# A change to a kernel

A Trainium2 kernel in Tile. Each change is traced through the code before it is run; then its result is given, and at the end why.

## The inputs

From the reference program:

~~~python
kernel_name = 'mk_gnn_preln_d1_gnn_r8_884bc8'
~~~

The reference program's inputs, by name, type and shape:

~~~text
x: float32 [12500, 128]
src: int32 [400000]
dst: int32 [400000]
edge_attr_32: float32 [400000, 32]
edge_weight1: float32 [400000, 1]
node_vec1: float32 [12500, 1]
L0_gnn_w_src: float32 [128, 128]
L0_gnn_b_src: float32 [128]
L0_gnn_w_dst: float32 [128, 128]
L0_gnn_fc_w1: float32 [32, 64]
L0_gnn_fc_b1: float32 [64]
L0_gnn_fc_w2: float32 [64, 64]
L0_gnn_fc_b2: float32 [64]
L0_gnn_fc_w3: float32 [64, 128]
L0_gnn_fc_b3: float32 [128]
L0_gnn_w_sep: float32 [128, 256]
L0_gnn_b_sep: float32 [256]
L0_gnn_alpha_dot: float32 [1, 8, 16]
L0_gnn_w_proj: float32 [128, 128]
L0_gnn_b_proj: float32 [128]
~~~

## The kernel

This version passes the check below. Parts that the changes do not touch are left out, as marked.

~~~python
from contextlib import ExitStack
import numpy as np
import concourse.bass as bass
import concourse.tile as tile
from concourse import mybir
from concourse.bass import ds
from concourse.masks import make_identity
from concourse._compat import with_exitstack
F32 = mybir.dt.float32
BF16 = mybir.dt.bfloat16
I32 = mybir.dt.int32
AF = mybir.ActivationFunctionType
ALU = mybir.AluOpType
AX = mybir.AxisListType
PSUM = bass.MemoryType.PSUM
DRAM = bass.MemoryType.DRAM
P = 128
C = 128
H = 8
RAD = 32
BANK = 512
FC = 64
ROW = C + H
RESTART = -(2.0**126)
SKIP = 2.0**20
LN_EPS = 1e-5
RP = 125
TPI = 125
SORT_T = 25
CH = 4
GRP = 16
T = 125
TS = 4
SEC = T * TS
W = 64
PR = 2 * SEC
MP = 8
MQ = 2 * MP
LAG = 13
@with_exitstack
def gnn_kernel(ctx: ExitStack, tc: tile.TileContext, a: dict, out: bass.AP):
    nc = tc.nc
    x, src, dst = a["x"], a["src"], a["dst"]
    ea, ew = a["edge_attr_32"], a["edge_weight1"]
    N, E = x.shape[0], src.shape[0]
    NB = -(-N // P)
    NT = E // P
    RC = E // RP
    NS = E // SEC
    NP = E // PR
    NM = NP // MP
    assert NT * P == E and RC * RP == E and NT % TPI == 0 and NT % SORT_T == 0
    assert NB <= P and N < SKIP and NP * PR == E and NM * MP == NP
    dram = ctx.enter_context(tc.tile_pool(name="dram", bufs=1, space=DRAM))
    const = ctx.enter_context(tc.tile_pool(name="const", bufs=1))
    t_src = dram.tile([N, C], F32, name="t_src")
    t_dst = dram.tile([N + W, C], F32, name="t_dst")
    agg = dram.tile([N + W, ROW], F32, name="agg")
    xb = dram.tile([N, C], F32, name="xb")
    win = dram.tile([NS * W, ROW], F32, name="win")
    ends_d = dram.tile([1, 2 * NS + 2], I32, name="ends_d")
    max_d = dram.tile([H, 2 * NS], F32, name="max_d")
    sc_d = [dram.tile([MP // 2, P, SEC], F32, name=f"sc_d{i}") for i in range(2)]
    dstp = dram.tile([E + 2, 1], I32, name="dstp")
    same = dram.tile([1, E + 1], BF16, name="same")
    src_s = dram.tile([E, 1], I32, name="src_s")
    ew_s = dram.tile([E, 1], F32, name="ew_s")
    ea_s = dram.tile([E, RAD], F32, name="ea_s")
    NF = N // P
    tail = N - NF * P
    assert NB == NF + 1
    XG = 14
# ... lines 73 to 76 left out
    Q = len(quads)
    def rows(t):
        return P if t < NF else tail
    def blocks(t0, t1):
        return [(P, t0, min(t1, NF))] * (t0 < NF) + [(tail, NF, NB)] * (t1 > NF)
    ident = const.tile([P, P], F32, name="ident")
    make_identity(nc, ident)
    eps = const.tile([P, 1], F32, name="eps")
    nc.vector.memset(eps, LN_EPS)
    ones = const.tile([P, P], F32, name="ones")
    nc.vector.memset(ones, 1.0)
    carry = const.tile([P, 3, 1], F32, name="carry")
    nc.vector.memset(carry, 0.0)
    bad = const.tile([1, 1], I32, name="bad")
    lane = const.tile([P, P], F32, name="lane")
    nc.gpsimd.iota(lane, pattern=[[1, P]], base=0, channel_multiplier=0,
                   allow_small_or_imprecise_dtypes=True)
    part = const.tile([P, 1], F32, name="part")
# ... lines 95 to 98 left out
    z = const.tile([RP, zc * ROW], F32, name="z")
    nc.gpsimd.memset(z, 0.0)
    base = const.tile([1, 2, NP], I32, name="base")
    dst_h = dst.rearrange("(k f e) -> f k e", f=2, e=SEC)
    def zero(i):
        av = agg[0:N, :].rearrange("(p t) c -> p (t c)", p=RP)
        nc.sync.dma_start(out=av[:, i * zc * ROW:(i + 1) * zc * ROW], in_=z)
        if i == 0:
            nc.sync.dma_start(out=agg[N:N + W, :], in_=z[:W, 0:ROW])
    NZ = N // RP // zc
    def mark():
        with tc.tile_pool(name="mark", bufs=1) as mp:
            cur = mp.tile([RP, RC], I32, name="cur")
            prev = mp.tile([RP, RC], I32, name="prev")
            nc.sync.dma_start(out=cur, in_=dstp[1:E + 1, :].rearrange("(p c) o -> p (c o)", p=RP))
            nc.sync.dma_start(out=prev, in_=dstp[0:E, :].rearrange("(p c) o -> p (c o)", p=RP))
            sm = mp.tile([RP, RC], BF16, name="sm")
            nc.vector.tensor_tensor(sm, prev, cur, op=ALU.not_equal)
            nc.vector.tensor_scalar(sm, sm, RESTART, None, op0=ALU.mult)
            nc.sync.dma_start(out=same[:, 0:E].rearrange("o (p c) -> (o p) c", p=RP), in_=sm)
    with tc.tile_pool(name="node", bufs=2) as np_, tc.tile_pool(name="node1", bufs=1) as n1, \
            tc.tile_pool(name="node_ps", bufs=2, space=PSUM) as nps, tc.manual_schedule():
        x_all = n1.tile([P, NB, C], F32, name="x_all")
        w_nodes = n1.tile([P, 2, C], F32, name="w_nodes")
        nc.scalar.dma_start(out=w_nodes[:, 0, :], in_=a["w_src"])
        nc.scalar.dma_start(out=w_nodes[:, 1, :], in_=a["w_dst"])
        for t0, t1 in groups:
            nc.sync.dma_start(out=x_all[:, t0:t1, :], in_=x_v[:, t0:t1, :])
        nc.sync.dma_start(out=x_all[:tail, NF, :], in_=x[NF * P:, :])
        w1b = const.tile([P, P], F32, name="w1b")
        nc.vector.memset(w1b, 0.0)
        w2b = const.tile([P, P], F32, name="w2b")
        w3b = const.tile([P, C], F32, name="w3b")
        b12 = const.tile([P, 2], F32, name="b12")
        CC = E // P
        cur = n1.tile([P, CC + 1], I32, name="cur")
        nc.vector.memset(cur[0:1, 0:1], -1)
        ends = n1.tile([100, 8, 2], I32, name="ends")
        eb = n1.tile([P, NS, 2], I32, name="eb")
        wt = {name: const.tile(shape, F32, name="c_" + name) for name, shape in (
# ... lines 139 to 142 left out
        def load_targets():
            nc.sync.dma_start(out=cur[:, 1:CC + 1], in_=dst.rearrange("(p c) -> p c", p=P))
            at = dst[CC - 1:CC]
            with nc.allow_non_contiguous_dma(reason="single targets"):
                nc.sync.dma_start(out=cur[1:P, 0:1], in_=bass.AP(at.tensor, at.offset, [[CC, P - 1], [1, 1]]))
                for f in range(2):
                    nc.sync.dma_start(out=base[:, f, :], in_=dst_h[f:f + 1, :, 0])
                at = dst[0:1]
                nc.sync.dma_start(out=ends, in_=bass.AP(
                    at.tensor, at.offset, [[8 * SEC, 100], [SEC, 8], [SEC - 1, 2]]))
# ... lines 153 to 170 left out
        mv = n1.tile([P, NB, 2], F32, name="mv")
        nc.vector.memset(mv, 1.0)
        rstd = n1.tile([P, NB], F32, name="rstd")
        shift = n1.tile([P, NB], F32, name="shift")
        hs, hTs = {}, {}
        G = 8
        def stats(t0, t1):
            for t in range(t0, t1):
                n = rows(t)
                st = np_.tile([P, nc.vector.BN_STATS_DIM], F32, name="st", bufs=4)
                nc.vector.bn_stats(st[:n], x_all[:n, t, :])
                nc.vector.bn_aggr(mv[:n, t, :], st[:n])
            s = slice(t0, t1)
            nc.scalar.activation(rstd[:, s], mv[:, s, 1], AF.Sqrt, bias=eps, scale=1.0)
            nc.vector.reciprocal(rstd[:, s], rstd[:, s])
            nc.vector.scalar_tensor_tensor(shift[:, s], mv[:, s, 0], -1.0, rstd[:, s],
                                           op0=ALU.mult, op1=ALU.mult)
        def norm(i):
            t0, t1 = quads[i]
            hs[i] = np_.tile([P, 4, C], F32, name="h", bufs=3)
            for t in range(t0, t1):
                n = rows(t)
                nc.scalar.activation(hs[i][:n, t - t0, :], x_all[:n, t, :], AF.Relu,
                                     bias=shift[:n, t:t + 1], scale=rstd[:n, t:t + 1])
        def turn(i):
            t0, t1 = quads[i]
            h = hs.pop(i)
            pt = nps.tile([P, 4, P], F32, name="pt")
            for t in range(t0, t1):
                n = rows(t)
                nc.tensor.transpose(pt[:, t - t0, :n], h[:n, t - t0, :], ident[:n, :n])
            hTs[i] = np_.tile([P, 4, P], F32, name="hT", bufs=3)
            w = (t1 - t0 - 1) * P + rows(t1 - 1)
            nc.vector.tensor_copy(hTs[i].rearrange("p u n -> p (u n)")[:, :w],
                                  pt.rearrange("p u n -> p (u n)")[:, :w])
        def products(i):
            t0, t1 = quads[i]
            hT = hTs.pop(i)
            ms = np_.tile([P, 2, 4, C], F32, name="ms", bufs=6)
            for v0 in range(t0, t1, 2):
                vs = range(v0, min(v0 + 2, t1))
                pm = nps.tile([P, 2, 2, C], F32, name="pm", bufs=4)
# ... lines 213 to 228 left out
        def fits():
            gt = n1.tile([P, CC], BF16, name="gt")
            nc.vector.tensor_tensor(gt, cur[:, 0:CC], cur[:, 1:CC + 1], op=ALU.is_gt)
            cnt = n1.tile([P, 2], F32, name="cnt")
            nc.vector.memset(cnt, 0.0)
            nc.vector.tensor_reduce(cnt[:, 0:1], gt, AX.X, ALU.add)
            span = n1.tile([100, 8], F32, name="span")
# ... lines 236 to 238 left out
            tot = nps.tile([1, 1], F32, name="tot", bufs=1)
# ... lines 240 to 244 left out
            none = n1.tile([1, 2], I32, name="none")
# ... lines 246 to 251 left out
        w_score = const.tile([C, C], F32, name="w_score")
        w_s = const.tile([C, 32], F32, name="w_s")
        b_s = const.tile([P, 1], F32, name="b_s")
        tgt = const.tile([P, NP], F32, name="tgt")
        far = const.tile([P, NS], BF16, name="far")
        v_out = const.tile([P, C], F32, name="v_out")
        def cuts():
            sm = n1.tile([P, CC], BF16, name="sm")
# ... lines 260 to 266 left out
            bvb = n1.tile([C, P], F32, name="bvb")
            nc.vector.tensor_copy(bvb, b_v.to_broadcast([C, P]))
            pv = nps.tile([P, 4, P], F32, name="pt")
            nc.tensor.matmul(pv[:, 0, :], bvb, w_proj, start=True, stop=True)
            nc.vector.tensor_copy(v_out, pv[:, 0, :])
            pb = nps.tile([P, 1], F32, name="pb", bufs=1)
# ... lines 273 to 302 left out
    def edges(src_r, ew_r, ea_t, key):
# ... lines 304 to 306 left out
        with tc.tile_pool(name=f"idx_{key}", bufs=1) as ip, \
                tc.tile_pool(name=f"ld_{key}", bufs=3) as lp, \
                tc.tile_pool(name=f"gt_{key}", bufs=6) as gp, \
                tc.tile_pool(name=f"sb_{key}", bufs=2) as sp, \
                tc.tile_pool(name=f"ps_{key}", bufs=2, space=PSUM) as pp, \
                tc.For_i(0, NT // TPI, 1, name=f"edges_{key}") as it:
            rows = ip.tile([TPI, 4, P], F32, name="rows")
            ri = ip.tile([TPI, 3, P], I32, name="ri")
# ... lines 315 to 319 left out
            go_on = ip.tile([TPI, P], F32, name="go_on")
# ... lines 321 to 323 left out
            cps = pp.tile([P, 4, P], F32, name="mlp")
            for k in range(4):
                nc.tensor.transpose(cps[:, k, :TPI], rows[:, k, :], ident[:TPI, :TPI])
            idx = ip.tile([P, 3, TPI], I32, name="idx")
            nc.vector.tensor_copy(idx, cps[:, 0:3, :TPI])
            wcol = ip.tile([P, TPI], F32, name="wcol")
            nc.vector.tensor_copy(wcol, cps[:, 3, :TPI])
            loaded = {}
            def loads(g):
                t0, n = g * GRP, min(GRP, TPI - g * GRP)
                e_t = lp.tile([P, GRP, RAD], F32, name="e_t")
                nc.sync.dma_start(out=e_t[:, :n, :], in_=ea_t[:, ds(it * TPI + t0, n), :])
                s_t = lp.tile([P, GRP * P], BF16, name="s_t")
                nc.scalar.dma_start(
                    out=s_t[:, :n * P],
                    in_=same[0:1, ds(it * (TPI * P) + t0 * P, n * P)].to_broadcast([P, n * P]))
                loaded[g] = (e_t, s_t)
            gathered = {}
            def gather(c):
                t0, n = chunks[c]
                gs = gp.tile([P, CH, C], F32, name="gs")
                gd = gp.tile([P, CH, C], F32, name="gd")
                for j in range(n):
                    for k, (g, table) in enumerate(((gs, t_src), (gd, t_dst))):
                        nc.gpsimd.indirect_dma_start(
                            out=g[:, j, :], out_offset=None, in_=table[:, :],
                            in_offset=bass.IndirectOffsetOnAxis(ap=idx[:, k, t0 + j:t0 + j + 1], axis=0))
                gathered[c] = (gs, gd)
            fronts = {}
            def front(c):
# ... lines 354 to 358 left out
                pe = pp.tile([RAD, CH * P], F32, name="mlp")
                for j in range(n):
                    nc.tensor.transpose(pe[:, j * P:(j + 1) * P], e_t[:, o + j, :], ident)
                eT = sp.tile([RAD, CH * P], F32, name="eT")
                nc.scalar.copy(eT[:, :w], pe[:, :w])
                p1 = pp.tile([FC, CH * P], F32, name="mlp")
                nc.tensor.matmul(p1[:, :w], w1, eT[:, :w], start=True, stop=True)
                h1 = sp.tile([FC, CH * P], F32, name="h1")
                nc.scalar.activation(h1[:, :w], p1[:, :w], AF.Silu, bias=b1, scale=1.0)
                dg = sp.tile([P, CH, P], F32, name="dg")
# ... lines 369 to 371 left out
                pm = pp.tile([P, CH * P], F32, name="msg")
# ... lines 373 to 377 left out
                p2 = pp.tile([FC, CH * P], F32, name="mlp")
                nc.tensor.matmul(p2[:, :w], w2, h1[:, :w], start=True, stop=True)
                h2 = sp.tile([FC, CH * P], F32, name="h2")
                nc.scalar.activation(h2[:, :w], p2[:, :w], AF.Silu, bias=b2, scale=1.0)
                p3 = pp.tile([C, CH * P], F32, name="mlp")
                nc.tensor.matmul(p3[:, :w], w3, h2[:, :w], start=True, stop=True)
                rad = sp.tile([C, CH * P], F32, name="rad")
                nc.scalar.activation(rad[:, :w], p3[:, :w], AF.Identity, bias=b3, scale=1.0)
                mT = sp.tile([C, CH * P], F32, name="mT", bufs=4)
                nc.vector.tensor_mul(mT[:, :w], pm[:, :w], rad[:, :w])
                pa = pp.tile([C, CH * P], F32, name="msg")
                nc.tensor.matmul(pa[:, :w], w_a, mT[:, :w], start=True, stop=True)
                al = sp.tile([C, CH * P], F32, name="al", bufs=4)
                nc.scalar.activation(al[:, :w], pa[:, :w], AF.Identity, bias=b_a, scale=1.0)
                sl = sp.tile([C, CH * P], F32, name="sl")
# ... lines 393 to 397 left out
            def scores(c):
# ... lines 399 to 403 left out
                S = pp.tile([C, CH * P], F32, name="sv")
                nc.tensor.matmul(S[:, :w], w_score, al[:, :w], start=True, stop=True)
                X = sp.tile([C, 3, CH * P + 1], F32, name="X", bufs=5)
# ... lines 407 to 413 left out
                ex = sp.tile([C, 2, CH * P], F32, name="ex", bufs=4)
# ... lines 415 to 421 left out
            def sums(c):
# ... lines 423 to 425 left out
                V = pp.tile([C, CH * P], F32, name="sv")
                nc.tensor.matmul(V[:, :w], w_v, mT[:, :w], start=True, stop=True)
                wv = sp.tile([C, CH * P], F32, name="wv")
# ... lines 429 to 440 left out
            def send(c):
                t0, n = chunks[c]
                X = states[c][0]
                ob = sp.tile([P, CH, ROW], F32, name="ob", bufs=3)
                for j0 in range(0, n, 2):
                    m = min(2, n - j0)
                    po = pp.tile([P, 2, ROW], F32, name="po")
# ... lines 448 to 460 left out
            NC = len(chunks)
# ... lines 462 to 485 left out
    def sort():
# ... lines 487 to 490 left out
        T = SORT_T
        with tc.tile_pool(name="so1", bufs=1) as k1, tc.tile_pool(name="so2", bufs=2) as k2, \
                tc.tile_pool(name="so_ps", bufs=1, space=PSUM) as kp:
            lane = k1.tile([P, P], F32, name="lane")
            nc.gpsimd.iota(lane, pattern=[[1, P]], base=0, channel_multiplier=0,
                           allow_small_or_imprecise_dtypes=True)
            part = k1.tile([P, 1], F32, name="part")
            nc.gpsimd.iota(part, pattern=[[0, 1]], base=0, channel_multiplier=1,
                           allow_small_or_imprecise_dtypes=True)
            below = k1.tile([P, P], F32, name="below")
            nc.vector.tensor_scalar(below, lane, part, None, op0=ALU.is_lt)
            above = k1.tile([P, P], F32, name="above")
            nc.vector.tensor_scalar(above, lane, part, None, op0=ALU.is_gt)
            place = k1.tile([P, NB], F32, name="place")
            nc.vector.memset(place, 0.0)
            def columns(it, more):
                ri = k2.tile([T, 2, P], I32, name="ri")
                nc.sync.dma_start(out=ri[:, 0, :], in_=dst_r[ds(it * T, T), :])
                lh = k2.tile([T, 2, P], I32, name="lh")
                nc.vector.tensor_scalar(lh[:, 0, :], ri[:, 0, :], P - 1, None, op0=ALU.bitwise_and)
                nc.vector.tensor_scalar(lh[:, 1, :], ri[:, 0, :], 7, None, op0=ALU.logical_shift_right)
                rows = k2.tile([T, 5, P], F32, name="rows")
                nc.vector.tensor_copy(rows[:, 0:2, :], lh)
                k = 2
                if more:
                    nc.sync.dma_start(out=ri[:, 1, :], in_=src_r[ds(it * T, T), :])
                    nc.sync.dma_start(out=rows[:, 4, :], in_=ew_r[ds(it * T, T), :])
                    nc.vector.tensor_copy(rows[:, 2:4, :], ri)
                    k = 5
                cp = kp.tile([P, 5, 32], F32, name="cp")
                for q in range(k):
                    nc.tensor.transpose(cp[:, q, :T], rows[:, q, :], ident[:T, :T])
                cols = k2.tile([P, 5, T], F32, name="cols")
                nc.vector.tensor_copy(cols[:, :k, :], cp[:, :k, :T])
                return cols
            def digits(cols, t):
                lo = k2.tile([P, P], F32, name="lo")
                nc.vector.tensor_scalar(lo, lane, cols[:, 0, t:t + 1], None, op0=ALU.is_equal)
                hi = k2.tile([P, NB], F32, name="hi")
                nc.vector.tensor_scalar(hi, lane[:, :NB], cols[:, 1, t:t + 1], None, op0=ALU.is_equal)
                return lo, hi
            with tc.For_i(0, NT // T, 1, name="count") as it:
                cols = columns(it, False)
                pc = kp.tile([P, NB], F32, name="pc")
                for t in range(T):
# ... lines 536 to 538 left out
            tot = kp.tile([P, NB], F32, name="pc")
            nc.tensor.matmul(tot, ones, place, start=True, stop=True)
            inc = k1.tile([P, NB], F32, name="inc")
            zer = k1.tile([P, NB], F32, name="zer")
            nc.vector.memset(zer, 0.0)
            nc.vector.tensor_tensor_scan(inc, tot, zer, 0.0, op0=ALU.add, op1=ALU.add)
            exc = k1.tile([P, NB], F32, name="exc")
            nc.vector.tensor_sub(exc, inc, tot)
            low = kp.tile([P, NB], F32, name="pg")
            nc.tensor.matmul(low, above, place, start=True, stop=True)
            nc.vector.tensor_add(place, low, exc)
            with tc.For_i(0, NT // T, 1, name="place") as it:
                cols = columns(it, True)
                ids = k2.tile([P, 2, T], I32, name="ids")
                nc.vector.tensor_copy(ids, cols[:, 2:4, :])
                e_t = k2.tile([P, T, RAD], F32, name="e_t")
                nc.sync.dma_start(out=e_t, in_=ea_t[:, ds(it * T, T), :])
                for t in range(T):
                    lo, hi = digits(cols, t)
                    lp = kp.tile([P, P], F32, name="lp")
                    nc.tensor.transpose(lp, lo, ident)
                    loT = k2.tile([P, P], F32, name="loT")
                    nc.vector.tensor_copy(loT, lp)
                    pg = kp.tile([P, NB], F32, name="pg")
                    nc.tensor.matmul(pg, loT, place, start=True, stop=True)
                    at = k2.tile([P, NB], F32, name="at")
                    nc.vector.tensor_mul(at, pg, hi)
                    base = k2.tile([P, 1], F32, name="base")
                    nc.vector.tensor_reduce(base, at, AX.X, ALU.add)
                    rp = kp.tile([P, P], F32, name="rp")
                    nc.tensor.transpose(rp, cols[:, 2, t:t + 1].to_broadcast([P, P]), ident)
                    eq = k2.tile([P, P], F32, name="eq")
                    nc.vector.scalar_tensor_tensor(eq, rp, cols[:, 2, t:t + 1], below,
                                                   op0=ALU.is_equal, op1=ALU.mult)
                    rank = k2.tile([P, 1], F32, name="rank")
                    nc.vector.tensor_reduce(rank, eq, AX.X, ALU.add)
                    pos = k2.tile([P, 2], I32, name="pos")
                    nc.vector.tensor_add(pos[:, 0:1], base, rank)
                    nc.vector.tensor_scalar(pos[:, 1:2], pos[:, 0:1], 1.0, None, op0=ALU.add)
                    pc = kp.tile([P, NB], F32, name="pc")
                    nc.tensor.matmul(pc, lo, hi, start=True, stop=True)
                    nc.vector.tensor_add(place, pc, place)
                    for table, row, q in ((ea_s, e_t[:, t, :], 0), (ew_s, cols[:, 4, t:t + 1], 0),
                                          (src_s, ids[:, 1, t:t + 1], 0), (dstp, ids[:, 0, t:t + 1], 1)):
                        nc.gpsimd.indirect_dma_start(
                            out=table[:, :], in_=row, in_offset=None,
                            out_offset=bass.IndirectOffsetOnAxis(ap=pos[:, q:q + 1], axis=0))
    def windows():
        src_t = src.rearrange("(t p) -> t p", p=T)
        dst_t = dst.rearrange("(t p) -> t p", p=T)
        ea_t = ea.rearrange("(k f p t) c -> k p f (t c)", f=2, p=T, t=TS)
        dst_p = dst.rearrange("(k f e) -> f k e", f=2, e=SEC)
        ew_p = ew.rearrange("(k e) o -> o k e", e=PR)
        with tc.tile_pool(name="wk2", bufs=2) as sp, tc.tile_pool(name="ps", bufs=1, space=PSUM) as pp, \
                tc.manual_schedule(), ExitStack() as held:
            lp = held.enter_context(tc.tile_pool(name="ld", bufs=2))
            prep, e_g, d_g, w_g, md, gath = {}, {}, {}, {}, {}, {}
            eTs, h1s, h2s, ohT, m3, mr, mTs, als, S_all, sms, Ps, Pem, pvx, ohs, accs, xs, Ms, pms, p3s = (
                {} for _ in range(19))
            def prep_load(u):
                t0 = u * P
                ri = lp.tile([P, 2, T], I32, name="ri")
                rb = lp.tile([P, 1], I32, name="rb")
                nc.sync.dma_start(out=ri[:, 0, :], in_=src_t[t0:t0 + P, :])
                nc.sync.dma_start(out=ri[:, 1, :], in_=dst_t[t0:t0 + P, :])
                at = dst_t[t0:t0 + P, 0:1]
                (step, _), *_ = at.ap
                at = bass.AP(at.tensor, at.offset, [[step * TS, P // TS], [0, TS], [1, 1]])
                with nc.allow_non_contiguous_dma(reason="a word per tile"):
                    nc.sync.dma_start(out=rb, in_=at)
                prep[u] = (ri, rb)
            def prep_make(u):
                ri, rb = prep[u]
                rows = lp.tile([P, 2, T], F32, name="rows", bufs=1)
                rf = lp.tile([P, 1], F32, name="rf", bufs=1)
                nc.vector.tensor_copy(rf, rb)
                nc.vector.tensor_copy(rows[:, 0, :], ri[:, 0, :])
                nc.vector.tensor_scalar(rows[:, 1, :], ri[:, 1, :], rf, None, op0=ALU.subtract)
                pt = pp.tile([T, 2, P], F32, name="misc")
                for j in range(2):
                    nc.tensor.transpose(pt[:, j, :], rows[:, j, :], ident)
                idx = lp.tile([P, P], I32, name="idx")
                nc.vector.memset(idx[96:P, :], 0)
                nc.vector.tensor_copy(idx[:T, :], pt[:, 0, :])
                loc = sp.tile([T, P], F32, name="loc", bufs=3)
                nc.vector.tensor_copy(loc, pt[:, 1, :])
                prep[u] = (idx, loc)
            def load_e(k):
                e_g[k] = lp.tile([T, 2, TS * RAD], F32, name="e_t", bufs=4)
                nc.scalar.dma_start(out=e_g[k], in_=ea_t[k])
            def load_d(g):
                d_g[g] = lp.tile([P, 2, SEC], I32, name="d_b")
                for f in range(2):
                    nc.sync.dma_start(
                        out=d_g[g][f * W:(f + 1) * W],
                        in_=dst_p[f:f + 1, 2 * g:2 * g + 2, :].to_broadcast([W, 2, SEC]))
            def load_w(k):
                w_g[k] = lp.tile([P, PR], F32, name="w_b", bufs=4)
                nc.sync.dma_start(out=w_g[k], in_=ew_p[:, k, :].to_broadcast([P, PR]))
            def load_md(k):
                md[k] = lp.tile([P, C], F32, name="md", bufs=5)
                at = [nc.sync.value_load(base[0:1, f, k:k + 1]) for f in range(2)]
                for f in range(2):
                    nc.sync.dma_start(out=md[k][f * W:(f + 1) * W, :], in_=t_dst[ds(at[f], W), :])
            def split_md(k, i):
                if i == 0:
                    m3[k] = lp.tile([P, 3, C], BF16, name="m3")
                    nc.scalar.copy(m3[k][:, 0, :], md[k])
                elif i == 1:
                    mr[k] = lp.tile([P, C], F32, name="mr")
                    nc.vector.tensor_sub(mr[k], md.pop(k), m3[k][:, 0, :])
                elif i == 2:
                    nc.scalar.copy(m3[k][:, 1, :], mr[k])
                else:
                    nc.vector.tensor_sub(m3[k][:, 2, :], mr.pop(k), m3[k][:, 1, :])
            def gather(k, f):
                gs = lp.tile([P, TS, C], F32, name=f"gs{f}", bufs=2)
                idx, _ = prep[k // 16]
                for j in range(TS):
                    t = k % 16 * 8 + f * TS + j
                    nc.gpsimd.indirect_dma_start(
                        out=gs[:, j, :], out_offset=None, in_=t_src[:, :],
                        in_offset=bass.IndirectOffsetOnAxis(ap=idx[:, t:t + 1], axis=0))
                gath[k, f] = gs
            def e_T(k):
                ev = e_g.pop(k)
                pe = pp.tile([P, 2, T], F32, name="m1")
                for g in range(2):
                    nc.tensor.transpose(pe[:, g, :], ev[:, g, :], ident[:T, :T])
                eTs[k] = sp.tile([P, 2 * T], F32, name="eT")
                nc.scalar.copy(eTs[k], pe.rearrange("p g e -> p (g e)"))
            def mlp1(k):
                p1 = [pp.tile([P, 2 * T], F32, name=n) for n in ("m1", "misc")]
                for q in range(2):
                    s = slice(q * 2 * RAD, (q + 1) * 2 * RAD)
                    nc.tensor.matmul(p1[q], w1b[s, :], eTs[k][s, :], start=True, stop=True)
                h1s[k] = sp.tile([P, SEC], F32, name="h1")
                h1v = h1s[k].rearrange("x (f p q) -> x q f p", f=2, q=2)
                for q in range(2):
                    nc.scalar.activation(h1v[:, q], p1[q].rearrange("x (f p) -> x f p", f=2),
                                         AF.Silu, bias=b12[:, 0:1], scale=1.0)
            def mlp2(k):
                p2 = pp.tile([P, 2, BANK], F32, name="p3")
                h1 = h1s.pop(k)
                for h in range(2):
                    s = slice(h * FC, (h + 1) * FC)
# ... lines 685 to 688 left out
                h2s[k] = sp.tile([P, SEC], F32, name="h2")
# ... lines 690 to 692 left out
            def one_hot_T(k):
                ohT[k] = sp.tile([P, SEC], BF16, name="ohT")
                nc.vector.tensor_scalar(ohT[k], d_g[k // 2][:, k % 2, :], tgt[:, k:k + 1], None,
                                        op0=ALU.is_equal)
            def mlp3(k):
                p3s[k] = pp.tile([C, 2, BANK], F32, name="p3")
                for f in range(2):
                    s = slice(f * FC, (f + 1) * FC)
                    nc.tensor.matmul(p3s[k][:, f, 0:SEC], w3b[s, :], h2s[k][s, :], start=True, stop=True)
            def weighted(k):
                p3 = p3s.pop(k)
                rad = sp.tile([C, PR], F32, name="rad", bufs=1)
                mTs[k] = sp.tile([C, PR], F32, name="mT", bufs=LAG + 1)
                for f in range(2):
                    s = slice(f * SEC, (f + 1) * SEC)
                    nc.vector.scalar_tensor_tensor(rad[:, s], p3[:, f, 0:SEC], b3, w_g[k][:, s],
                                                   op0=ALU.add, op1=ALU.mult)
                    nc.vector.scalar_tensor_tensor(mTs[k][:, s], pms.pop((k, f)), b_n, rad[:, s],
                                                   op0=ALU.add, op1=ALU.mult)
            def sources(k, f):
                gs = gath.pop((k, f))
                pms[k, f] = pp.tile([C, SEC], F32, name=f"pm{f}")
                for t in range(TS):
                    nc.tensor.matmul(pms[k, f][:, t * T:(t + 1) * T], gs[:T, t, :], ident[:T, :T],
                                     start=(t == 0), stop=False, is_transpose=True, skip_group_check=True)
            def message(k):
                for j in range(3):
                    for f in range(2):
                        s = slice(f * W, (f + 1) * W)
                        nc.tensor.matmul(pms[k, f], m3[k][s, j, :], ohT[k][s, :], start=False, stop=(j == 2),
                                         skip_group_check=True)
            def alphas(k, f):
                pa = pp.tile([C, SEC], F32, name="pa")
                nc.tensor.matmul(pa, w_a, mTs[k][:, f * SEC:(f + 1) * SEC], start=True, stop=True)
                sl = sp.tile([C, SEC], F32, name="sl")
                nc.scalar.activation(sl, pa, AF.Silu, bias=b_a, scale=1.0)
                al = sp.tile([C, SEC], F32, name="al", bufs=6)
                nc.vector.scalar_tensor_tensor(al, pa, 0.25, sl, op0=ALU.mult, op1=ALU.add)
                als[2 * k + f] = al
            def scores(k):
                ps = pp.tile([P, SEC], F32, name="pa")
                for j in range(4):
                    nc.tensor.matmul(ps[32 * j:32 * j + 32, :], w_s, als.pop(2 * k - 2 + j),
                                     start=True, stop=True)
                Sp = sp.tile([P, SEC], F32, name="Sp")
# ... lines 738 to 740 left out
                if b == MP // 2 - 1:
                    S_all[m] = sp.tile([P, SEC], F32, name="S")
# ... lines 743 to 745 left out
            def load_sm(m):
                sms[m] = sp.tile([P, SEC + 1], BF16, name="sm")
                at = same[0:1, m * MQ * SEC:m * MQ * SEC + 1]
                at = bass.AP(at.tensor, at.offset, [[SEC, MQ], [0, H], [1, SEC + 1]])
                nc.sync.dma_start(out=sms[m], in_=at)
            def softmax_up(m):
                Ms[m] = sp.tile([P, 2, SEC], F32, name="M")
                nc.vector.tensor_tensor_scan(Ms[m][:, 0, :], sms[m][:, 0:SEC], S_all[m], RESTART,
                                             op0=ALU.add, op1=ALU.max)
            def softmax_down(m):
                M = Ms[m]
                nc.vector.tensor_tensor_scan(M[:, 1, ::-1], sms[m][:, SEC:0:-1], M[:, 0, ::-1], RESTART,
                                             op0=ALU.add, op1=ALU.max)
            def softmax_exp(m):
                M = Ms[m]
                nc.vector.tensor_sub(M[:, 0, :], S_all[m], M[:, 1, :])
                Ps[m] = sp.tile([P, SEC], F32, name="Pr", bufs=1)
                nc.scalar.activation(Ps[m], M[:, 0, :], AF.Exp)
                with nc.allow_non_contiguous_dma(reason="the maxima at the sections' ends"):
                    for e in range(2):
                        at = max_d[0:1, m * MQ * 2 + e:m * MQ * 2 + e + 1]
                        at = bass.AP(at.tensor, at.offset, [[2, MQ], [2 * NS, H], [1, 1]])
                        o = e * (SEC - 1)
                        nc.sync.dma_start(out=at, in_=M[:, 1, o:o + 1])
            def softmax_T(m):
                pt = pp.tile([T, TS, P], F32, name="misc")
                for t in range(TS):
                    nc.tensor.transpose(pt[:, t, :], Ps[m][:, t * T:(t + 1) * T], ident)
                Pem[m] = sp.tile([T, TS, MQ, H], F32, name="Pem")
                nc.scalar.copy(Pem[m].rearrange("p t q h -> p t (q h)"), pt)
            def weights(c):
                pvx[c] = sp.tile([T, 2, TS, ROW], F32, name="pvx")
                q = c % MP * 2
                for f in range(2):
                    nc.scalar.copy(pvx[c][:, f, :, C:ROW], Pem[c // MP][:, :, q + f, :])
            def one_hot(c):
                _, loc = prep[c // 16]
                ohs[c] = sp.tile([T, 8, W], F32, name="oh")
                t0 = c % 16 * 8
                nc.vector.tensor_tensor(
                    ohs[c][:, :, 0:W - 1], lane[:T, 0:W - 1].unsqueeze(1).to_broadcast([T, 8, W - 1]),
                    loc[:, t0:t0 + 8].unsqueeze(2).to_broadcast([T, 8, W - 1]), op=ALU.is_equal)
                nc.vector.tensor_tensor(
                    ohs[c][:, :, W - 1].rearrange("p (f t) -> p f t", f=2),
                    loc[:, t0:t0 + 8].rearrange("p (f t) -> p f t", f=2),
                    far[:T, 2 * c:2 * c + 2].unsqueeze(2).to_broadcast([T, 2, TS]), op=ALU.is_equal)
            def values(c, f):
                V = pp.tile([T, TS, C], F32, name="V") if c < NP - LAG else \
                    pp.tile([T, TS, C], F32, name=f"pm{f}")
                for t in range(TS):
                    o = f * SEC + t * T
                    nc.tensor.matmul(V[:, t, :], mTs[c][:, o:o + T], w_v, start=True, stop=True)
                q = c % MP * 2 + f
                nc.vector.tensor_mul(
                    pvx[c][:, f, :, 0:C].rearrange("p t (h k) -> p t h k", h=H),
                    V.rearrange("p t (h k) -> p t h k", h=H),
                    Pem[c // MP][:, :, q, :].unsqueeze(3).to_broadcast([T, TS, H, C // H]))
            def sums(c):
                acc = pp.tile([P, ROW], F32, name="misc")
                for t in range(TS):
                    for f in range(2):
                        nc.tensor.matmul(acc[f * W:(f + 1) * W, :], ohs[c][:, f * TS + t, :],
                                         pvx[c][:, f, t, :], start=(t == 0), stop=(t == TS - 1),
                                         skip_group_check=True)
                ob = sp.tile([P, ROW], F32, name="ob", bufs=3)
                nc.scalar.copy(ob, acc)
                accs[c] = ob
            def store_win(c):
                nc.sync.dma_start(out=win[c * P:(c + 1) * P, :], in_=accs[c])
            def store(c, f):
                at = nc.sync.value_load(base[0:1, f, c:c + 1])
                nc.sync.dma_start(out=agg[ds(at, W - 1), :], in_=accs[c][f * W:(f + 1) * W - 1, :])
            def load_x(i):
                xs[i] = lp.tile([P, 4, C], F32, name="xs")
                for n, t0, t1 in blocks(*quads[i]):
                    o = quads[i][0]
                    nc.sync.dma_start(out=xs[i][:n, t0 - o:t1 - o, :],
                                      in_=x_v[:, t0:t1, :] if n == P else x[NF * P:N, :].unsqueeze(1))
            def add_x(i):
                t = xs.pop(i)
                for n, t0, t1 in blocks(*quads[i]):
                    u = t[:n, t0 - quads[i][0]:t1 - quads[i][0], :]
                    nc.vector.tensor_tensor(u, u, b_out[:n].unsqueeze(1).to_broadcast([n, t1 - t0, C]), op=ALU.add)
                    nc.sync.dma_start(out=xb_v[:, t0:t1, :] if n == P else xb[NF * P:N, :].unsqueeze(1), in_=u)
            def has(k):
                return 0 <= k < NP
# ... lines 832 to 914 left out
            cp = held.enter_context(tc.tile_pool(name="cm", bufs=1))
            NE = 2 * NS
            NA = NE // (4 * P) * 4 * P
            NC = -(-NE // P)
            differ = cp.tile([P, NE + 1], BF16, name="differ")
            cuts = cp.tile([P, NE], BF16, name="cuts")
            mx = cp.tile([P, NE], F32, name="mx")
            up = cp.tile([P, NE + 1], F32, name="up")
            de = cp.tile([P, NE], F32, name="de")
            rn = cp.tile([P, NE], F32, name="rn")
            obs = cp.tile([P, NC, ROW], F32, name="obs")
            ids = cp.tile([P, NC], I32, name="ids")
            rows_w = win.rearrange("(s w) c -> s w c", w=W)
            rrs, nodes, tots = {}, {}, {"n": rn}
            def ends_load():
                nodes[0] = cp.tile([P, NE + 2], I32, name="node")
                nc.sync.dma_start(out=nodes[0], in_=ends_d[0:1, :].to_broadcast([P, NE + 2]))
                nodes[1] = cp.tile([NC, 2, P], I32, name="to")
                nc.vector.memset(nodes[1], -1)
                for j in range(2):
                    nc.sync.dma_start(out=nodes[1][0:NC - 1, j, :], in_=ends_d[:, 1 + j:1 + j + (NC - 1) * P]
                                      .rearrange("o (g p) -> (o g) p", p=P))
                    nc.sync.dma_start(out=nodes[1][NC - 1:NC, j, 0:NE - (NC - 1) * P],
                                      in_=ends_d[:, 1 + j + (NC - 1) * P:1 + j + NE])
            def maxima_load(e0, e1):
                at = max_d[0:1, e0:e0 + 1]
                nc.sync.dma_start(out=mx[:, e0:e1], in_=bass.AP(
                    at.tensor, at.offset, [[NE, H], [0, C // H], [1, e1 - e0]]))
            def rows_load(g):
                rrs[g] = cp.tile([P, 4, ROW], F32, name="rr", bufs=2)
                q = P // 2
                for i in range(2):
                    nc.sync.dma_start(
                        out=rrs[g][i * q:(i + 1) * q], in_=rows_w[g * 4 * q:(g + 1) * 4 * q, i * (W - 1), :]
                        .rearrange("(j p) c -> p j c", j=4))
            def marks():
                nc.vector.tensor_tensor(differ, nodes[0][:, 1:NE + 2], nodes[0][:, 0:NE + 1], op=ALU.not_equal)
                nc.vector.tensor_scalar(cuts, differ[:, 0:NE], RESTART, None, op0=ALU.mult)
                nc.vector.memset(up[:, 0:1], 0.0)
                nc.gpsimd.memset(obs[:, :, C:ROW], 1.0)
                tots["d"] = cp.tile([P, NE], F32, name="node")
            def places():
                on = cp.tile([NC, P], F32, name="on")
                to = nodes[1]
                nc.vector.tensor_tensor(on, to[:, 0, :], to[:, 1, :], op=ALU.is_equal)
                nc.vector.scalar_tensor_tensor(on, on, SKIP, to[:, 0, :], op0=ALU.mult, op1=ALU.add)
                pt = pp.tile([P, NC], F32, name="m1")
                nc.tensor.transpose(pt, on, ident[:NC, :NC])
                nc.vector.tensor_copy(ids, pt)
            def maxima(e0, e1):
                nc.vector.tensor_tensor_scan(up[:, 1 + e0:1 + e1], cuts[:, e0:e1], mx[:, e0:e1],
                                             up[:, e0:e0 + 1] if e0 else RESTART, op0=ALU.add, op1=ALU.max)
            def factors(e0, e1):
                e = slice(e0, e1)
                nc.vector.tensor_add(de[:, e], up[:, e0:e1], cuts[:, e])
                nc.vector.tensor_sub(de[:, e], de[:, e], up[:, 1 + e0:1 + e1])
                nc.scalar.activation(de[:, e], de[:, e], AF.Exp)
                nc.vector.tensor_sub(mx[:, e], mx[:, e], up[:, 1 + e0:1 + e1])
                nc.scalar.activation(mx[:, e], mx[:, e], AF.Exp)
                nc.vector.tensor_mul(mx[:, e0 + 1:e1:2], mx[:, e0 + 1:e1:2], differ[:, e0 + 1:e1:2])
            def columns(g):
                pt = pp.tile([P, 2, 4, P], F32, name="p3")
                rx = cp.tile([P, 4, C], F32, name="rx")
# ... lines 978 to 983 left out
                for k, r in enumerate(tots.values()):
                    nc.vector.tensor_mul(
                        r[:, e].rearrange("p (j s i) -> p j i s", j=4, i=2),
                        pt[:, k].rearrange("p j (i s) -> p j i s", i=2),
                        mx[:, e].rearrange("p (j s i) -> p j i s", j=4, i=2))
            def totals(e0, e1):
                for r in tots.values():
                    nc.vector.tensor_tensor_scan(r[:, e0:e1], de[:, e0:e1], r[:, e0:e1],
                                                 r[:, e0 - 1:e0] if e0 else 0.0, op0=ALU.mult, op1=ALU.add)
            def quotients(e0, e1):
                e = slice(e0, e1)
                nc.vector.tensor_scalar(de[:, e], tots["d"][:, e], 1e-16, None, op0=ALU.add)
                nc.vector.reciprocal(de[:, e], de[:, e])
                nc.vector.tensor_mul(mx[:, e], rn[:, e], de[:, e])
            def back(g0, g1):
                pt = pp.tile([P, 4, P], F32, name="pa")
                w = min(P, NE - (g1 - 1) * P)
                for g in range(g0, g1):
                    nc.tensor.transpose(pt[:w, g - g0, :], mx[:, g * P:g * P + w], ident)
                nc.scalar.copy(obs[:w, g0:g1, 0:C], pt[:w, 0:g1 - g0, :])
            def scatter(g):
                w = min(P, NE - g * P)
                st = nc.gpsimd.indirect_dma_start(
                    out=agg[0:N, :], in_=obs[:w, g, :], in_offset=None,
                    out_offset=bass.IndirectOffsetOnAxis(ap=ids[:w, g:g + 1], axis=0),
                    bounds_check=N - 1, oob_is_err=False)
                tc.declare_no_dep(st.ins, group="combined", reason="each node's row is written once")
                tc.add_to_no_dep_group("combined", st.ins)
# ... lines 1012 to 1032 left out
            rb = cp.tile([2 * q, ROW], F32, name="rb")
            for i in range(2):
                nc.sync.dma_start(out=rb[i * q:(i + 1) * q, :], in_=rows_w[NS - q:NS, i * (W - 1), :])
            pt = pp.tile([P, 2, 2 * q], F32, name="misc")
            nc.tensor.transpose(pt[:, 0, :], rb[:, 0:C], ident[:2 * q, :2 * q])
            rx = cp.tile([2 * q, C], F32, name="rbx")
# ... lines 1039 to 1052 left out
    with fit.Else():
        for i in range(NZ):
            zero(i)
        with tc.tile_pool(name="none", bufs=1) as op:
            none = op.tile([1, 1], I32, name="none")
# ... lines 1058 to 1060 left out
        with tc.tile_pool(name="bias", bufs=1) as op:
            bias = op.tile([RP, C], F32, name="bias")
            nc.sync.dma_start(out=bias, in_=a["b_src"].to_broadcast([RP, C]))
            td = op.tile([RP, N // RP, C], F32, name="td")
# ... lines 1065 to 1068 left out
            xt = op.tile([RP, N // RP, C], F32, name="xt")
# ... lines 1070 to 1076 left out
    with tc.tile_pool(name="fin", bufs=3) as fp, tc.tile_pool(name="fin1", bufs=1) as f1, \
            tc.tile_pool(name="fin_ps", bufs=3, space=PSUM) as fps, tc.manual_schedule():
        x_all = f1.tile([P, NB, C], F32, name="x_fin")
        agg_v = agg[0:NF * P, :].rearrange("(p t) c -> p t c", t=NF)
        out_v = out[0:NF * P, :].rearrange("(p t) c -> p t c", t=NF)
        for t0, t1 in groups:
            nc.scalar.dma_start(out=x_all[:, t0:t1, :], in_=xb_v[:, t0:t1, :])
        nc.scalar.dma_start(out=x_all[:tail, NF, :], in_=xb[NF * P:N, :])
        gs, qs, qTs, has = {}, {}, {}, {}
        XQ = 12
        starts = list(range(0, NB, XQ))
        def load_g(i):
            gs[i] = fp.tile([P, XQ, ROW], F32, name="g", bufs=4)
            for n, t0, t1 in blocks(starts[i], min(starts[i] + XQ, NB)):
                o = starts[i]
                nc.sync.dma_start(out=gs[i][:n, t0 - o:t1 - o, :],
                                  in_=agg_v[:, t0:t1, :] if n == P else agg[NF * P:N, :].unsqueeze(1))
        def quotients(i):
            r = fp.tile([P, XQ, H], F32, name="r")
            has[i] = fp.tile([P, XQ], F32, name="has")
            qs[i] = fp.tile([P, XQ, C], F32, name="q")
# ... lines 1098 to 1108 left out
        def turn(i):
            t0, t1 = quads[i]
            q, o = qs[t0 // XQ], t0 // XQ * XQ
            pt = fps.tile([P, 4, P], F32, name="pt")
            for t in range(t0, t1):
                n = rows(t)
                nc.tensor.transpose(pt[:, t - t0, :n], q[:n, t - o, :], ident[:n, :n])
            w = (t1 - t0 - 1) * P + rows(t1 - 1)
            qTs[i] = fp.tile([P, 4, P], F32, name="qT")
            nc.scalar.copy(qTs[i].rearrange("p u n -> p (u n)")[:, :w], pt.rearrange("p u n -> p (u n)")[:, :w])
        def finish(i):
            t0, t1 = quads[i]
            qT = qTs.pop(i)
            py = fps.tile([P, 4, C], F32, name="py")
# ... lines 1123 to 1134 left out
        NG = len(starts)
# ... lines 1136 to 1147 left out
def kernel(**inputs):
    import concourse.bacc as _bacc
    from concourse.bass_utils import run_bass_kernel_spmd as _run
    def rows(v):
        return np.ascontiguousarray(v)
    g = {k.removeprefix("L0_gnn_"): np.asarray(v) for k, v in inputs.items()}
# ... lines 1154 to 1171 left out
    for name, v in given.items():
        arrays[f"in_{name}"] = rows(v)
        aps[name] = nc.dram_tensor(f"in_{name}", v.shape, mybir.dt.from_np(v.dtype), kind="ExternalInput").ap()
    out = nc.dram_tensor("out", g["x"].shape, F32, kind="ExternalOutput").ap()
# ... lines 1176 to 1179 left out
~~~

## The check

Each version is built for the chip and then run in the instruction-level simulator with its race detector on. The run must end, and the outputs must be finite and agree with the reference within bounds. A version can fail by a data race, a semaphore race, a deadlock, NaN or inf, wrong values, a read of memory that it has not written, or a refusal by the build. The simulator fills memory that was never written with NaN and refuses most reads of bytes that still belong to an earlier tile. Tile gives a tile its slot at its first write; tiles of one tag take their slots in the order in which the code first writes them, while other ready work may be reordered; a deadlock over slots is found when the kernel is built.

## Change 1, to the kernel above

~~~diff
--- before.py
+++ after.py
@@ -584,7 +584,7 @@
                             out=table[:, :], in_=row, in_offset=None,
                             out_offset=bass.IndirectOffsetOnAxis(ap=pos[:, q:q + 1], axis=0))
     def windows():
-        src_t = src.rearrange("(t p) -> t p", p=T)
+        src_t = src.rearrange("(t p) -> t p", p=P)
         dst_t = dst.rearrange("(t p) -> t p", p=T)
         ea_t = ea.rearrange("(k f p t) c -> k p f (t c)", f=2, p=T, t=TS)
         dst_p = dst.rearrange("(k f e) -> f k e", f=2, e=SEC)
@@ -597,10 +597,10 @@
                 {} for _ in range(19))
             def prep_load(u):
                 t0 = u * P
-                ri = lp.tile([P, 2, T], I32, name="ri")
+                ri = lp.tile([P, 2, P], I32, name="ri")
                 rb = lp.tile([P, 1], I32, name="rb")
-                nc.sync.dma_start(out=ri[:, 0, :], in_=src_t[t0:t0 + P, :])
-                nc.sync.dma_start(out=ri[:, 1, :], in_=dst_t[t0:t0 + P, :])
+                nc.sync.dma_start(out=ri[:T, 0, :], in_=src_t[u * T:(u + 1) * T, :])
+                nc.sync.dma_start(out=ri[:, 1, 0:T], in_=dst_t[t0:t0 + P, :])
                 at = dst_t[t0:t0 + P, 0:1]
                 (step, _), *_ = at.ap
                 at = bass.AP(at.tensor, at.offset, [[step * TS, P // TS], [0, TS], [1, 1]])
@@ -609,19 +609,18 @@
                 prep[u] = (ri, rb)
             def prep_make(u):
                 ri, rb = prep[u]
-                rows = lp.tile([P, 2, T], F32, name="rows", bufs=1)
+                rows = lp.tile([P, 2, P], F32, name="rows", bufs=1)
                 rf = lp.tile([P, 1], F32, name="rf", bufs=1)
                 nc.vector.tensor_copy(rf, rb)
-                nc.vector.tensor_copy(rows[:, 0, :], ri[:, 0, :])
-                nc.vector.tensor_scalar(rows[:, 1, :], ri[:, 1, :], rf, None, op0=ALU.subtract)
-                pt = pp.tile([T, 2, P], F32, name="misc")
-                for j in range(2):
-                    nc.tensor.transpose(pt[:, j, :], rows[:, j, :], ident)
-                idx = lp.tile([P, P], I32, name="idx")
-                nc.vector.memset(idx[96:P, :], 0)
-                nc.vector.tensor_copy(idx[:T, :], pt[:, 0, :])
+                nc.vector.tensor_copy(rows[:T, 0, :], ri[:T, 0, :])
+                nc.vector.tensor_scalar(rows[:, 1, 0:T], ri[:, 1, 0:T], rf, None, op0=ALU.subtract)
+                pt = pp.tile([P, 2, P], F32, name="misc")
+                nc.tensor.transpose(pt[:, 0, 0:T], rows[:T, 0, :], ident[:T, :T])
+                nc.tensor.transpose(pt[:T, 1, :], rows[:, 1, 0:T], ident)
+                idx = lp.tile([P, T], I32, name="idx")
+                nc.vector.tensor_copy(idx, pt[:, 0, 0:T])
                 loc = sp.tile([T, P], F32, name="loc", bufs=3)
-                nc.vector.tensor_copy(loc, pt[:, 1, :])
+                nc.vector.tensor_copy(loc, pt[:T, 1, :])
                 prep[u] = (idx, loc)
             def load_e(k):
                 e_g[k] = lp.tile([T, 2, TS * RAD], F32, name="e_t", bufs=4)
@@ -652,14 +651,16 @@
                 else:
                     nc.vector.tensor_sub(m3[k][:, 2, :], mr.pop(k), m3[k][:, 1, :])
             def gather(k, f):
-                gs = lp.tile([P, TS, C], F32, name=f"gs{f}", bufs=2)
-                idx, _ = prep[k // 16]
-                for j in range(TS):
-                    t = k % 16 * 8 + f * TS + j
+                gs = lp.tile([P, TS, C], F32, name=f"gs{f}", bufs=3)
+                u = k // 16
+                idx, _ = prep[u]
+                e0 = (k % 16 * 2 + f) * SEC
+                t0 = -(-e0 // P)
+                for t in range(t0, (e0 + SEC - 1) // P + 1):
                     nc.gpsimd.indirect_dma_start(
-                        out=gs[:, j, :], out_offset=None, in_=t_src[:, :],
+                        out=gs[:, t - t0, :], out_offset=None, in_=t_src[:, :],
                         in_offset=bass.IndirectOffsetOnAxis(ap=idx[:, t:t + 1], axis=0))
-                gath[k, f] = gs
+                    gath[u, t] = gs[:, t - t0, :]
             def e_T(k):
                 ev = e_g.pop(k)
                 pe = pp.tile([P, 2, T], F32, name="m1")
@@ -710,11 +711,18 @@
                     nc.vector.scalar_tensor_tensor(mTs[k][:, s], pms.pop((k, f)), b_n, rad[:, s],
                                                    op0=ALU.add, op1=ALU.mult)
             def sources(k, f):
-                gs = gath.pop((k, f))
                 pms[k, f] = pp.tile([C, SEC], F32, name=f"pm{f}")
-                for t in range(TS):
-                    nc.tensor.matmul(pms[k, f][:, t * T:(t + 1) * T], gs[:T, t, :], ident[:T, :T],
-                                     start=(t == 0), stop=False, is_transpose=True, skip_group_check=True)
+                e0 = (k % 16 * 2 + f) * SEC
+                e1 = e0 + SEC
+                for t in range(e0 // P, (e1 - 1) // P + 1):
+                    a, b = max(e0, t * P), min(e1, (t + 1) * P)
+                    n = b - t * P
+                    if a == t * P:
+                        nc.tensor.matmul(pms[k, f][:, a - e0:b - e0], gath[k // 16, t][:n], ident[:n, :n],
+                                         start=(a == e0), stop=False, is_transpose=True, skip_group_check=True)
+                    else:
+                        nc.tensor.matmul(pms[k, f][:, 0:b - e0], gath[k // 16, t], ident[:, a - t * P:P],
+                                         start=True, stop=False, skip_group_check=True)
             def message(k):
                 for j in range(3):
                     for f in range(2):
~~~

### Trace

1. The diff, hunk by hunk.
   - `src_t` changes from 125-edge rows to 128-edge rows.
   - `prep_load`: `ri` grows to `[P, 2, P]`. Plane 0 takes `src_t[u * T:(u + 1) * T]` on 125 partitions, and plane 1 takes targets in columns 0:125.
   - `prep_make`: `rows`, `pt` (tag "misc") and `idx` change shape, and the memset of `idx[96:P, :]` goes.
   - `gather`: tags gs0 and gs1 go from 2 to 3 slots, the tile range is computed, and `gath` is keyed `(u, t)`.
   - `sources`: reads up to five gathered tiles, the first possibly through a plain matmul with `ident[:, a - t * P:P]`. The pop is gone.

2. Sizes. `ends` holds 100 x 8 sections, so NS = 800, E = 400000, NP = 400 and NT = 3125. `src_t` is then [3125, 128] and `dst_t` stays [3200, 125]. One `u` covers 16 pairs = 16000 edges = 125 x 128 = 128 x 125. For u = 0 the source rows are 0:125, for u = 12 they are 1500:1625, for u = 24 they are 3000:3125. The last ends exactly at 3125, so nothing runs out of bounds. DMA shapes are [125,128] into `ri[:T, 0, :]` and [128,125] into `ri[:, 1, 0:T]`. They match.

3. Does `prep_make` read an unwritten byte? `rows[:T, 0, :]` is copied from `ri[:T, 0, :]`, and `rows[:, 1, 0:T]` from `ri[:, 1, 0:T]`. The first transpose takes [125,128] with `ident[:T, :T]` into `pt[:, 0, 0:T]` = [128,125]. The second takes [128,125] with `ident` into `pt[:T, 1, :]` = [125,128]. The later copies read exactly those two regions. The unwritten corners, partitions 125 to 127 of plane 0 and columns 125 to 127 of plane 1, have no reader. The second transpose may clear written-bits over the bank, but the Trainium skill's PSUM page says only bits are cleared, not data, and nothing accumulates here. `pt` is 1024 bytes, inside its one bank.

4. Is the removed memset still needed? `idx` is now [128,125] and `tensor_copy(idx, pt[:, 0, 0:T])` writes all of it. Each gather reads one column on 128 partitions, all real sources. `loc` still comes from the 125-edge layout, so the one-hot code and `sums` keep their meaning.

5. Gather ranges, with j = k%16*2+f and e0 = 500j.
   - j = 0: tiles 0..3. j = 1: ceil(500/128) = 4 to 999//128 = 7. j = 2: 8..11.
   - j = 10: e0 = 5000, ceil = 40, 5499//128 = 42, three tiles.
   - j = 31: e0 = 15500, ceil = 122, 15999//128 = 124, three tiles.
   
   Could five be needed in a tile with TS = 4 places? The offset of the first multiple is 12j mod 128, and the count is (499 - offset)//128 + 1, at most 4. Three occurs at j = 10, 21 and 31, giving 29 x 4 + 3 x 3 = 125, every column once. The unwritten fourth place in those three tiles has no key in `gath`, so no reader.

6. `sources` by hand.
   - j = 0: t = 0, 1, 2 give 128 columns each. t = 3 has n = 116 and fills 384:500.
   - j = 1: e0 = 500, t = 3, a = 500, b = 512, offset 116, width 12, output 0:12. Then t = 4, 5, 6 fill 12:396 and t = 7 has b = 1000, n = 104, filling 396:500.
   - j = 31: t = 121, offset 15500 - 15488 = 12, width 116. Then 122, 123, 124 fill 116:500 with n = 128.
   
   Coverage is complete. The plain matmul gives sum over e of g[e,c] * ident[e, off+m], which is g[off+m, c], the right edge. All 128 rows of that tile were gathered, so no NaN is multiplied by zero. Operands are fp32 in SBUF with an fp32 PSUM output.

7. Accumulation bits. The first instruction has start True in either branch, because `a == e0` holds on the first trip only. It clears the bits of the whole bank over all four quadrants as C = 128. Later fp32 transposes with start False land on clear bits and overwrite disjoint columns, setting the bits. `message` then adds over 0:500. The Trainium skill notes that an fp32 transpose does set the bits, so the sum is right with the mixed forms too.

8. Is a tile from the previous section still alive? sources(k,0) reads the last tile of gs1 for k-1, and sources(k,1) reads the last of gs0 for k. At k%16 == 0, f = 0, e0 is 0 and no earlier group is touched. With two slots, gather(k+2,1) took the place of k, whose last reader was sources(k,1). With three slots it takes the place of k-1, whose last reader is sources(k,0). For gs0, gather(k+3,0) takes the place of k, whose last reader is sources(k,1). That is no stricter than the old demand, which the unchanged order of calls met. The exact order sits in the left-out `step`, but the requirement does not tighten. Stale `gath` entries are overwritten only by key and never read later.

9. Row tiles in one bank. At k = 2, f = 1, e1 = 3000 and n = 3000 - 2944 = 56, so the last transpose uses partitions 0 to 55. `message` later writes the same bank from partitions 64 to 127. Formerly 125 rows were used. Could these two overlap? The Trainium skill warns against different row tiles writing one bank at once. In `message`, the f = 0 matmul on partitions 0:64 comes first; it uses the same rows as the short transpose, and matmuls start and complete in program order. The f = 1 matmul starts only behind it, so its writes trail the transpose's. This closes on order for the chip, though thinly, and it remains the residual risk in the check.

10. Space. The gs tags add 2 x 2048 bytes, and `ri`, `rows` and `idx` barely move. The "ld" pool comes to about 53800 bytes, "wk2" to about 128100 (`mT` alone 14 x 4000). The constants are some 17300, those left out included. About 200000 of about 212,800 bytes stands, a margin above the growth. PSUM remains m1, misc, p3 (2), pm0, pm1, pa, V = 8 banks.

11. Weighing. Indices, coverage, bits, lifetimes and space close. The riskiest new access is sources(k,0) reading the gs1 tile of k-1, closed by `bufs=3`. Second is the short transpose sharing pm1 with the upper-row matmuls, closed by matmul order. The forecast is a pass.

Verdict before the run: it passes the check (chance of passing: 77 in 100).

### Result

The version failed with a data race.

~~~text
PsumBankConflict: PSUM bank conflict (core 0): PE WRITE(pm1_59375) and the earlier PE WRITE(pm1_59375) both use PSUM bank 5, partitions 0-31, and nothing orders them: the earlier instruction is PE instruction #20811 and engine PE is only synchronized with PE instructions through #20801. PSUM collision: two Tensor Engine matmuls from different row tiles (stationary operands at SBUF partitions 0 and 64, tiling mode 64x128) write the same PSUM bank quadrant (partitions 0-127 and 0-127) without ordering. The PE array runs different row tiles of one tiling mode concurrently; on trn2 this is NRT error 1004 (PSUM_COLLISION) at 4 or more fp32 columns per matmul and silently wrong sums at 1-2 columns.
Prior Instruction I-59380 :  PE Matmult wait:S[DMASW5_49]>=6224 out=[dt.float32@pm1_59375_set+452:[[500, 128], [1, 48]]] in=[dt.float32@ident_74_set:[[128, 48], [1, 48]], dt.float32@gs1_59102_set+384:[[512, 48], [1, 128]]] start_tensor_calc=False stop_tensor_calc=False is_transpose=True tile_size=(64, 128) tile_position=(0, 0) 
Current Instruction I-59427 :  PE Matmult out=[dt.float32@pm1_59375_set:[[500, 128], [1, 500]]] in=[dt.bfloat16@ohT_59288_set+32000:[[500, 64], [1, 500]], dt.bfloat16@m3_59196_set+24576:[[384, 64], [1, 128]]] start_tensor_calc=False stop_tensor_calc=False tile_size=(64, 128) tile_position=(64, 0) ldweights=False 
~~~

## Trying a fix

Step 9 found it but wrongly trusted queue order. The prior instruction is the 48-row transpose of j = 27, 14000 - 13952 = 48, at tile position (0, 0) of pm1; `message` writes that bank from (64, 0). A full-height matmul leaves the 64x128 mode.

~~~diff
--- before.py
+++ after.py
@@ -718,10 +718,10 @@
                     a, b = max(e0, t * P), min(e1, (t + 1) * P)
                     n = b - t * P
-                    if a == t * P:
-                        nc.tensor.matmul(pms[k, f][:, a - e0:b - e0], gath[k // 16, t][:n], ident[:n, :n],
+                    if b - a == P:
+                        nc.tensor.matmul(pms[k, f][:, a - e0:b - e0], gath[k // 16, t], ident,
                                          start=(a == e0), stop=False, is_transpose=True, skip_group_check=True)
                     else:
-                        nc.tensor.matmul(pms[k, f][:, 0:b - e0], gath[k // 16, t], ident[:, a - t * P:P],
-                                         start=True, stop=False, skip_group_check=True)
+                        nc.tensor.matmul(pms[k, f][:, a - e0:b - e0], gath[k // 16, t], ident[:, a - t * P:n],
+                                         start=(a == e0), stop=False, skip_group_check=True)
             def message(k):
                 for j in range(3):
~~~

Every instruction of `sources` now spans 128 rows, so no 64-row tile precedes `message` in pm1. A last partial tile selects edges 0 to n - 1 through `ident[:, 0:n]`, onto clear bits and disjoint columns. All 128 rows are gathered, so zeros meet finite values. No tile or slot is added. What may remain is a later fault that the stopped run hid, such as slot order in left-out lines; a pass is likely. Chance of passing: 88 in 100.

The patched version passed the check.

The run confirms that full-height matmuls for all partial pieces pass this check; the patched version was not run on a chip. The patch cures the fault by removing the short row tile, without adding a wait. It gives up the transpose form also on last partial pieces that could have kept it, such as those of f = 0, whose bank `message` writes from rows 0 to 63, and those of f = 1 with more than 64 rows.

## Why change 1 failed

The deciding rule is on the Trainium skill's PSUM page: different row tiles of one tiling mode must not write the same bank × quadrant at the same time, and software has to synchronise them; queue order does not. Before the change every transpose in `sources` read `gs[:T, t, :]`, 125 rows, which no 64-row tile can hold. Both matmuls are wider than the four columns from which the page reports error 1004, but that alone does not show harm on a chip for this pair.

The trace in hindsight. Step 9 went wrong. It found the right kind of pair, a short transpose (n = 56 at k = 2, f = 1) against the `message` matmul on rows 64 to 127, then closed it with "matmuls start and complete in program order" and "its writes trail the transpose's". Ordered starts and ends do not keep the two from being in flight together: the Trainium skill's TensorE page has matmuls in distinct row groups start about 4 ns apart. The f = 0 matmul between them writes `pm0` from rows 0 to 63 and is no wait.

The printed slices show the two row tiles: `[:n]` with n = 48 against `m3[k][s, j, :]` with `s` starting at 64, both in the 64x128 mode. Step 11 repeated "closed by matmul order". Other f = 1 sections also give n of 64 or less (of all of them 56, 64, 40 and 48 exceed 32, and the rest fit a 32-row tile); the message shows only the 48 case and says nothing of the rest. Whether other TensorE work stands between the transpose and `message` in those sections is decided by the order of calls in lines left out.

To carry over. When a change varies the number of contraction rows of a matmul or transpose, or their start partition, check whether they fit a row tile of 64 rows or fewer, and whether another row tile of the same tiling mode writes the same PSUM bank and quadrant with nothing that synchronises the two. TensorE program order does not close that case.
